# A change to a kernel

A Trainium2 kernel in raw Bass. Each change is traced through the code before it is run; then its result is given, and at the end why.

## The inputs

From the reference program:

~~~python
kernel_name = 'mk_xattn_ffn_d1_seqx_r8_b32f87'
~~~

The reference program's inputs, by name, type and shape:

~~~text
x: float32 [16, 128, 256]
ctx_2048: float32 [16, 128, 256]
L0_xattn_time_decay: float32 [256]
L0_xattn_time_first: float32 [256]
L0_ffn_Wg: float32 [16, 256]
L0_ffn_W1: float32 [16, 176, 256]
L0_ffn_W3: float32 [16, 176, 256]
L0_ffn_W2: float32 [16, 256, 176]
L0_ffn_Ws1: float32 [352, 256]
L0_ffn_Ws3: float32 [352, 256]
L0_ffn_Ws2: float32 [256, 352]
~~~

## The kernel

This version passes the check below. Parts that the changes do not touch are left out, as marked.

~~~python
from contextlib import ExitStack
import numpy as np
import concourse.bass as bass
from concourse import mybir
ALU = mybir.AluOpType
ACT = mybir.ActivationFunctionType
AX = mybir.AxisListType
F32 = mybir.dt.float32
F32R = mybir.dt.float32r
BF16 = mybir.dt.bfloat16
F16 = mybir.dt.float16
I32 = mybir.dt.int32
U32 = mybir.dt.uint32
P = 128
NB = 16
C = 256
NT = NB * P
E = 16
NS = 2
NG, GS = 4, 4
TOP, TOP_G = 4, 2
I = 176
IH = I // 2
GB = 4
G = NB // GB
N = GB * P
BLK = NT * TOP // P + E - 1
BW = BLK + 1
LATE = 9
LAST = 4
NEG = -1e38
EPS = 1e-5
PAD = 100000.0
def ds(start, size):
    return bass.ds(start, size)
def xattn_moe_kernel(nc, x, ctx, decay, first, wg, w13, w2, out):
    xhat_dram = nc.dram_tensor("xhat_rows", [NT, C], F32, kind="Internal").ap()
    pair_dram = nc.dram_tensor("pair_rows", [TOP * NT, C], F32, kind="Internal").ap()
# ... lines 39 to 42 left out
    with ExitStack() as stack:
        top = [(nc.sbuf_base + 63) // 64 * 64]
        def place(name, shape, dt, at=None):
            size = int(np.prod(shape[1:])) * mybir.dt.size(dt)
            size = (size + 31) // 32 * 32
            where = top if at is None else at
            t = nc.alloc_sbuf_tensor_at(name, shape, dt, offset=where[0])
            where[0] += size
            return t
        SL = NS + E
        here = [top[0]]
        w13_hi = place("w13_hi", [P, SL, 2, 2 * I], F32R)
        at_lo13 = [top[0]]
        w13_lo = place("w13_lo", [P, SL, 2, 2 * I], F32R)
        at_hi2 = [top[0]]
        w2_hi = place("w2_hi", [P, SL, 2, C], F32R)
        at_lo2 = [top[0]]
        w2_lo = place("w2_lo", [P, SL, 2, C], F32R)
        w13_raw = place("w13_raw", [P, SL, 2, 2 * I], F32, [at_lo13[0]])
        w2_raw = place("w2_raw", [P, SL, 2, C], F32, [at_lo2[0]])
        early13 = (SL - LATE) * 2 * 2 * I * 4
        early2 = (SL - LATE) * 2 * C * 4
        z1, z2 = [here[0] + early13], [at_lo13[0] + early13]
        z3, z4 = [at_hi2[0] + early2], [at_lo2[0] + early2]
# ... lines 67 to 78 left out
        wg_lo = place("wg_lo", [P, 2, E], F32R)
        logits = place("logits", [P, NB, E], F32)
        topv = place("topv", [P, NB, 8], F32)
        rows_in = place("rows_in", [P, BW], I32)
        rows_out = place("rows_out", [P, BW], I32)
        block_slot = place("block_slot", [1, BW], I32)
        before = place("before", [P, P], BF16)
# ... lines 86 to 101 left out
        num = place("num0", [P, N], F32, z2), place("num1", [P, N], F32, z4)
        xhat = place("xhat", [P, GB, C], F32, z3)
        den = place("den", [P, N], F32, z3)
        pp = place("pp0", [P, N + 1], F32, z3), place("pp1", [P, N + 1], F32, z3)
# ... lines 106 to 118 left out
        half_neg = place("half_neg", [P, GB], F32, z3)
        assert z1[0] <= here[0] + SL * 4 * I * 4 and z2[0] <= at_lo13[0] + SL * 4 * I * 4
        assert z3[0] <= at_hi2[0] + SL * 2 * C * 4 and z4[0] <= at_lo2[0] + SL * 2 * C * 4, z4
        last13, last2 = LAST * 4 * I * 4, LAST * 2 * C * 4
        t1 = [here[0] + SL * 4 * I * 4 - last13]
        onehot = place("onehot", [P, NB * TOP, E], F32, t1)
        cmp_gt = place("cmp_gt", [P, NB, E], F32, t1)
        score = place("score", [P, NB, E], F32, t1)
        masked = place("masked", [P, NB, E], F32, t1)
        t2 = [at_lo13[0] + SL * 4 * I * 4 - last13]
        picked = place("picked", [P, NB * TOP, E], F32, t2)
        cmp_eq = place("cmp_eq", [P, NB, E], F32, t2)
        total = place("total", [P, E, NB], F32, t2)
        pos = place("pos", [P, NB, E], F32, t2)
        RING = 16
        t3 = [at_hi2[0] + SL * 2 * C * 4 - last2]
        hot_q = place("hot_q", [P, RING, P], F16, t3)
        t4 = [at_lo2[0] + SL * 2 * C * 4 - last2]
        hot_blk = place("hot_blk", [P, RING, BW], F16, t4)
        listed = place("listed", [P, TOP, BW], F32, t1)
# ... lines 139 to 161 left out
        reset = place("reset", [P, E, NB], F32, t2)
        assert t1[0] <= here[0] + SL * 4 * I * 4 and t2[0] <= at_lo13[0] + SL * 4 * I * 4
        assert t3[0] <= at_hi2[0] + SL * 2 * C * 4 and t4[0] <= at_lo2[0] + SL * 2 * C * 4, (t3, t4)
        pairs_in = place("pairs_in", [P, TOP, NB, C], F32, [here[0]])
        pk = [stack.enter_context(nc.psum_tensor(f"bank{i}", [P, 512], F32)) for i in range(8)]
        def sem(name):
            return stack.enter_context(nc.semaphore(name))
        def need(eng, s, count):
            if not isinstance(count, int) or count > 0:
                eng.wait_ge(s, count)
        x_loaded = [sem(f"x_loaded{i}") for i in range(3)]
        ctx_loaded = [sem(f"ctx_loaded{i}") for i in range(2)]
        small_loaded = sem("small_loaded")
        CHUNKS = [(0, 2), (2, 5), (5, SL - LATE), (SL - LATE, SL - LAST), (SL - LAST, SL)]
# ... lines 176 to 185 left out
        kt_ready = sem("kt_ready")
        kT_ready, k_ready = sem("kT_ready"), sem("k_ready")
        pp_ready, d_raw, d_ready = sem("pp_ready"), sem("d_raw"), sem("d_ready")
        clamp_ready, exp_ready, kv_ready = sem("clamp_ready"), sem("exp_ready"), sem("kv_ready")
        kv_used = sem("kv_used")
        wkv_ready, yT_ready, x1_ready = sem("wkv_ready"), sem("yT_ready"), sem("x1_ready")
        xhat_ready = sem("xhat_ready")
        FF = {}
        for kind in ("s", "r"):
            for what in ("xT_ready", "xhi_ready", "xlo_ready", "h13_ready", "silu_ready", "h_ready", "hT_ready",
                         "hhi_ready", "hlo_ready", "y_ready"):
                FF[kind, what] = sem(f"{kind}_{what}")
        logits_ready, logits_copied, z_added, gated = sem("logits_ready"), sem("logits_copied"), sem("z_added"), sem("gated")
        wg_split = sem("wg_split")
        whi_ready, wlo_ready, wlo_last = sem("whi_ready"), sem("wlo_ready"), sem("wlo_last")
        vstep = sem("vstep")
        pstep = sem("pstep")
        shifted, scores_exp = sem("shifted"), sem("scores_exp")
        mask_ready, ranks_ready = sem("mask_ready"), sem("ranks_ready")
        hot_ready, hot_used, list_ready = sem("hot_ready"), sem("hot_used"), sem("list_ready")
        rows_ready, route_done = sem("rows_ready"), sem("route_done")
        gathered = [sem(f"gathered{i}") for i in range(4)]
        y_staged = sem("y_staged")
        scattered = [sem(f"scattered{i}") for i in range(2)]
        summed = sem("summed")
        block = stack.enter_context(nc.Block())
        HS = 2 * G
        UNITS = NB * NS
        def f32(ap):
            return ap.bitcast(F32)
        def first_part():
            done, allowed = [0], [0]
            def units(count):
                for _ in range(count):
                    if done[0] < allowed[0]:
                        yield "ffn", done[0]
                        done[0] += 1
            def router(g, b):
                if b < GB:
                    yield from units(NS * (GB * (g - 1) + b + 1) - done[0])
                yield "router", g, b
                if b:
                    allowed[0] = NS * (GB * g + b)
            yield from [("ln1", 0), ("key", 0), ("key", 1), ("max", 0), ("clamp", 0), ("max", 1), ("clamp", 1)]
            yield from [("ln1", 1), ("split", 0)]
            for s in range(HS):
                g, ahead, routed = s // 2, s + 2 < HS, s % 2 == 0 and s
                if ahead:
                    yield "key", s + 2
                yield "sums", s
                if s:
                    yield "x1", s - 1
                if s and s % 2 == 0:
                    yield "ln2", g - 1
                if routed:
                    yield from router(g - 1, 0)
                yield from units(1)
                if ahead:
                    yield "max", s + 2
                yield "ratio", s
                if routed:
                    yield from router(g - 1, 1)
                yield from units(1)
                if ahead:
                    yield "clamp", s + 2
                if s + 1 < SL - LATE:
                    yield "split", s + 1
                if routed:
                    yield from router(g - 1, 2)
                yield "recip", s
                if routed:
                    yield from router(g - 1, 3)
                yield from units(1)
                yield "wkv", s
                if routed:
                    yield from router(g - 1, 4)
                if s % 2 and g + 2 < G:
                    yield "ln1", g + 2
                yield from units(1)
            yield "x1", HS - 1
            yield "ln2", G - 1
            for b in range(GB + 1):
                yield from router(G - 1, b)
            allowed[0] = UNITS + 4
            for part in ("scores", "top", "mask", "ranks", "blocks", "places"):
                yield part,
                yield from units(1)
            for k in range(TOP):
                yield "lists", k
                yield from units(1)
            yield from units(UNITS)
        order = list(first_part())
        @block.sync
        def _(sp):
            def load_x(g):
                if g >= 3:
                    sp.wait_ge(x1_ready, 2 * (g - 2))
                sp.dma_start(x_in[:, g % 3], x_t[:, g * GB:(g + 1) * GB, :]).then_inc(x_loaded[g % 3], 16)
            def load_ctx(g):
                if g >= 2:
                    sp.wait_ge(kv_ready, 2 * (g - 1))
                sp.dma_start(v_in[:, g % 2], ctx[:, g]).then_inc(ctx_loaded[g % 2], 16)
            def load_weights(n):
                a, b = CHUNKS[n]
                sp.dma_start(w13_raw[:, a:b], w13[:, a:b]).then_inc(w_loaded[n], 16)
                sp.dma_start(w2_raw[0:IH, a:b], w2[:, a:b]).then_inc(w_loaded[n], 16)
            load_x(0)
            sp.dma_start(td[:], decay).then_inc(small_loaded, 16)
            sp.dma_start(tf[:], first).then_inc(small_loaded, 16)
            sp.dma_start(wg_raw[:], wg).then_inc(small_loaded, 16)
            load_ctx(0)
            load_x(1)
            load_weights(0)
            load_ctx(1)
            load_x(2)
            load_weights(1)
            load_weights(2)
            load_ctx(2)
            load_x(3)
            for g in range(G):
                sp.wait_ge(xhat_ready, GB * (g + 1))
                sp.dma_start(xhat_t[:, g * GB:(g + 1) * GB, :], xhat[:]).then_inc(xhat_stored, 16)
                if g == 0:
                    load_ctx(3)
# ... lines 310 to 325 left out
        def _(pool):
            steps_done = [0]
            def step(ins):
                steps_done[0] += 1
                ins.then_inc(pstep, 1)
                return steps_done[0]
# ... lines 332 to 350 left out
            def power(l, g, ready, done):
                pool.wait_ge(ready, g + 1)
                n = step(pool.tensor_scalar(vpe[:], mv[l][:, :, 1], EPS, None, ALU.add))
                pool.wait_ge(pstep, n)
                need(pool, (kt_ready, xhat_ready)[l], GB * g)
                n = step(pool.tensor_tensor(rstd[l][:], vpe[:], half_neg[:], ALU.pow))
                pool.wait_ge(pstep, n)
                n = step(pool.tensor_tensor(shift[l][:], mv[l][:, :, 0], rstd[l][:], ALU.mult))
                pool.wait_ge(pstep, n)
                pool.tensor_scalar(shift[l][:], shift[l][:], -1.0, None, ALU.mult).then_inc(done, 1)
            def split_lo(slot):
                pool.wait_ge(whi_ready, 2 * (slot + 1))
                pool.tensor_tensor(w13_lo[:, slot], w13_raw[:, slot], f32(w13_hi[:, slot]), ALU.subtract).then_inc(wlo_ready, 1)
                pool.tensor_tensor(w2_lo[0:IH, slot], w2_raw[0:IH, slot], f32(w2_hi[0:IH, slot]), ALU.subtract).then_inc(wlo_ready, 1)
            for what, *a in order:
                if what == "ln1":
                    power(0, a[0], mv1_ready, rstd1_ready)
                elif what == "ln2":
                    power(1, a[0], mv2_ready, rstd2_ready)
                elif what == "max":
                    s = a[0]
                    pool.wait_ge(pp_ready, s + 1)
# ... lines 373 to 375 left out
                    pool.memset(wkv_d[:, 0:N:P], NEG).then_inc(d_ready, 1)
                elif what == "clamp":
                    s = a[0]
                    pool.wait_ge(exp_ready, 2 * (s + 1))
                    pool.wait_ge(ctx_loaded[s // 2 % 2], 16 * (s // 4 + 1))
                    need(pool, kv_used, s - 1)
                    pool.tensor_tensor(kv[s % 2][:], clamp_pos[s % 2][:],
                                       v_in[:, s // 2 % 2, s % 2].unsqueeze(1).broadcast_to([P, 2, N]),
                                       ALU.mult).then_inc(kv_ready, 1)
                elif what == "split":
                    split_lo(a[0])
            for slot in range(SL - LATE, SL - LAST):
                split_lo(slot)
            pool.wait_ge(FF["s", "h13_ready"], UNITS)
            pool.wait_ge(xhat_stored, 16 * G)
            pool.wait_ge(rows_ready, 1)
            def gather(i):
                need(pool, FF["r", "xT_ready"], i - 3)
                pool.indirect_dma_start(g_rows[:, i % 4, :], None, xhat_dram,
                                        bass.IndirectOffsetOnAxis(ap=rows_in[:, i:i + 1].bitcast(U32), axis=0)
                                        ).then_inc(gathered[i % 4], 16)
            AHEAD = 10
# ... lines 398 to 402 left out
                pool.wait_ge(y_staged, i + 1)
                pool.indirect_dma_start(pair_dram, bass.IndirectOffsetOnAxis(ap=rows_out[:, i:i + 1].bitcast(U32), axis=0),
                                        y_rows[:, i % 2, :], None, bounds_check=TOP * NT - 1, oob_is_err=False
                                        ).then_inc(scattered[i % 2], 16)
        HT = pk[6], pk[3]
        YB = pk[7], pk[2]
        def run_blocks(eng, turn, head=None):
            LEAD, END = 7, BLK + 4
            rounds = (BLK - 2 - LEAD) // 4
            def single(i):
                if head:
                    head(None, i)
                turn(i, i % 4, lambda d: 0 <= i - d < BLK, None)
            for i in range(-2, LEAD):
                single(i)
            with eng.Fori(0, rounds) as m:
                if head:
                    head(m, 4 * m + LEAD)
                for u in range(LEAD, LEAD + 4):
                    turn(4 * m + u, u, lambda d: True, m)
            for i in range(LEAD + 4 * rounds, END):
                single(i)
        @block.scalar
        def _(act):
            act.wait_ge(small_loaded, 48)
            act.activation(wneg[:], td[:], ACT.Exp).then_inc(decay_exp, 1)
            act.activation(wg_hi[:], wg_raw[:], ACT.Copy).then_inc(wg_split, 1)
            def split_hi(slot):
                n = [n for n, (a, b) in enumerate(CHUNKS) if a <= slot < b][0]
                act.wait_ge(w_loaded[n], 32)
                act.activation(w13_hi[:, slot], w13_raw[:, slot], ACT.Copy).then_inc(whi_ready, 1)
                act.activation(w2_hi[0:IH, slot], w2_raw[0:IH, slot], ACT.Copy).then_inc(whi_ready, 1)
            def x_hi_part(kind, i, bank, free):
                act.wait_ge(FF[kind, "xT_ready"], i + 1)
                need(act, FF[kind, "h13_ready"], free)
                act.activation(x_hi[:, i % 2].rearrange("p c t -> p (c t)"), bank[:, 0:2 * P], ACT.Copy
                               ).then_inc(FF[kind, "xhi_ready"], 1)
            def scale_rows(l, b, dst, src, done):
                act.activation(dst, src, ACT.Identity, bias=shift[l][:, b:b + 1], scale=rstd[l][:, b:b + 1]
                               ).then_inc(done, 1)
            for what, *a in order:
                s = a[0] if a else None
                if what == "ln1":
                    act.wait_ge(rstd1_ready, s + 1)
                    need(act, kT_ready, 2 * s)
                    for b in range(GB):
                        scale_rows(0, b, k_t[:, b], x_in[:, s % 3, b], kt_ready)
                elif what == "ln2":
                    act.wait_ge(rstd2_ready, s + 1)
                    need(act, xhat_stored, 16 * s)
                    need(act, FF["s", "xT_ready"], GB * s)
                    for b in range(GB):
                        scale_rows(1, b, xhat[:, b], base[:, GB * s + b], xhat_ready)
                elif what == "key":
                    act.wait_ge(kT_ready, s + 1)
                    need(act, d_raw, s - 1)
                    act.activation(k_c[s % 2][:], pk[0][:], ACT.Copy).then_inc(k_ready, 1)
                elif what == "clamp":
                    act.wait_ge(d_ready, s + 1)
                    need(act, kv_used, s - 1)
                    for n, (over, under) in enumerate(((wdec, wneg), (uneg, tf))):
                        h_ = slice(s % 2, s % 2 + 1)
                        act.activation(clamp_pos[s % 2][:, n], wkv_d[:], ACT.Relu, bias=over[:, h_])
                        i = act.activation(clamp_neg[s % 2][:, n], wkv_d[:], ACT.Relu, bias=under[:, h_], scale=-1.0)
                    i.then_inc(clamp_ready, 1)
                    act.wait_ge(clamp_ready, s + 1)
                    act.activation(clamp_pos[s % 2][:], clamp_pos[s % 2][:], ACT.Exp, scale=-1.0).then_inc(exp_ready, 1)
                    act.activation(clamp_neg[s % 2][:], clamp_neg[s % 2][:], ACT.Exp, scale=-1.0).then_inc(exp_ready, 1)
                elif what == "split":
                    split_hi(s)
                elif what == "router":
                    g, b = a
                    if b < GB:
                        t = GB * g + b
                        act.wait_ge(FF["s", "xT_ready"], t + 1)
                        need(act, FF["s", "h13_ready"], 2 * (t - GB + 1))
                        act.activation(s_x_hi[:, b].rearrange("p c t -> p (c t)"), pk[7][:, 0:2 * P], ACT.Copy
                                       ).then_inc(FF["s", "xhi_ready"], 1)
                    else:
                        act.wait_ge(logits_ready, GB * (g + 1))
                        act.activation(logits[:, GB * g:GB * (g + 1)], pk[0][:, 0:GB * E].rearrange("p (b e) -> p b e", e=E),
                                       ACT.Copy).then_inc(logits_copied, GB)
                elif what == "ffn":
                    n = s
                    if n < UNITS:
                        act.wait_ge(FF["s", "h13_ready"], n + 1)
                        need(act, FF["s", "hT_ready"], n - 3)
                        act.activation(h[:, n % 4], pk[4 + n % 2][:, 0:I], ACT.Tanh, scale=0.5).then_inc(FF["s", "silu_ready"], 1)
                    w = n - 2
                    if 0 <= w < UNITS:
                        act.wait_ge(FF["s", "hT_ready"], w + 1)
                        need(act, FF["s", "y_ready"], w - 1)
                        act.activation(h_hi[0:IH, w % 2].rearrange("p c t -> p (c t)"), HT[w % 2][0:IH, 0:2 * P],
                                       ACT.Copy).then_inc(FF["s", "hhi_ready"], 1)
                elif what == "scores":
                    act.wait_ge(shifted, 1)
                    act.activation(score[:], masked[:], ACT.Exp).then_inc(scores_exp, 1)
                elif what == "blocks":
                    for slot in range(SL - LATE, SL - LAST):
                        split_hi(slot)
            for slot in range(SL - LAST, SL):
                split_hi(slot)
            act.wait_ge(FF["s", "y_ready"], UNITS)
            def x_part(i, u):
                act.wait_ge(FF["r", "xT_ready"], i + 1)
                need(act, FF["r", "h13_ready"], i - 1)
                act.activation(x_hi[:, u % 2].rearrange("p c t -> p (c t)"), pk[u % 2][:, 0:2 * P], ACT.Copy
                               ).then_inc(FF["r", "xhi_ready"], 1)
            def turn(i, u, has, m):
                if has(0):
                    act.wait_ge(FF["r", "h13_ready"], i + 1)
                    need(act, FF["r", "hT_ready"], i - 3)
                    act.activation(h[:, u % 4], pk[4 + u % 2][:, 0:I], ACT.Silu).then_inc(FF["r", "silu_ready"], 1)
                if has(-2):
                    x_part(i + 2, u + 2)
                if has(2):
                    act.wait_ge(FF["r", "hT_ready"], i - 1)
                    need(act, FF["r", "y_ready"], i - 3)
                    act.activation(h_hi[0:IH, u % 2].rearrange("p c t -> p (c t)"), HT[u % 2][0:IH, 0:2 * P],
                                   ACT.Copy).then_inc(FF["r", "hhi_ready"], 1)
                if has(4):
                    act.wait_ge(FF["r", "y_ready"], i - 3)
                    need(act, scattered[u % 2], 16 * (i // 2 - 2 if m is None else 2 * m + u // 2 - 2))
                    act.activation(y_rows[:, u % 2], YB[u % 2][:, 0:C], ACT.Copy).then_inc(y_staged, 1)
            run_blocks(act, turn)
        @block.tensor
        def _(pe):
            pe.wait_ge(consts_ready, 7)
            def x_turn(kind, i, bank, rows):
                for c in range(2):
                    t = pe.transpose(bank[:, c * P:(c + 1) * P], rows[:, c * P:(c + 1) * P], ident[:])
                t.then_inc(FF[kind, "xT_ready"], 1)
            def products(out_, left_hi, left_lo, right_hi, right_lo):
                for c in range(2):
                    for n, (a, b) in enumerate(((left_hi, right_hi), (left_hi, right_lo), (left_lo, right_hi))):
                        m = pe.matmul(out_, a(c), b(c), start=(c == 0 and n == 0), stop=(c == 1 and n == 2))
                return m
            def h_turn(kind, b, bank):
                for c in range(2):
                    t = pe.transpose(bank[0:IH, c * P:(c + 1) * P], h[:, b, c * IH:(c + 1) * IH], ident[:])
                t.then_inc(FF[kind, "hT_ready"], 1)
            for what, *a in order:
                s = a[0] if a else None
                if what == "key":
                    pe.wait_ge(kt_ready, GB * (s // 2 + 1))
                    need(pe, k_ready, s)
                    need(pe, logits_copied, GB * ((s - 3) // 2))
                    for b in range(GB):
                        t = pe.transpose(pk[0][:, b * P:(b + 1) * P], k_t[:, b, (s % 2) * P:(s % 2 + 1) * P], ident[:])
                    t.then_inc(kT_ready, 1)
                elif what == "wkv":
                    pe.wait_ge(wkv_ready, s + 1)
                    need(pe, x1_ready, s)
                    for b in range(GB):
                        t = pe.transpose(pk[2][:, b * P:(b + 1) * P], num[s % 2][:, b * P:(b + 1) * P], ident[:])
                    t.then_inc(yT_ready, 1)
                elif what == "router":
                    g, b = a
                    t = GB * g + b
                    if b < GB:
                        pe.wait_ge(xhat_ready, t + 1)
                        need(pe, FF["s", "xlo_ready"], t)
                        x_turn("s", t, pk[7], xhat[:, b])
                    if b:
                        t -= 1
                        pe.wait_ge(FF["s", "xlo_ready"], t + 1)
                        pe.wait_ge(wg_split, 2)
                        if b == 1:
                            pe.wait_ge(k_ready, min(2 * g + 5, HS))
                        for c in range(2):
                            for m, (l, r) in enumerate(((s_x_hi, wg_hi), (s_x_hi, wg_lo), (s_x_lo, wg_hi), (s_x_lo, wg_lo))):
                                m_ = pe.matmul(pk[0][:, (b - 1) * E:b * E], l[:, b - 1, c], r[:, c],
                                               start=(c == 0 and m == 0), stop=(c == 1 and m == 3))
                        m_.then_inc(logits_ready, 1)
                elif what == "ffn":
                    n = s
                    if n < UNITS:
                        if n == 0:
                            pe.wait_ge(wlo_ready, 4)
                        need(pe, FF["s", "h_ready"], n - 1)
                        b = n // 2 % GB
                        products(pk[4 + n % 2][:, 0:2 * I], lambda c: s_x_hi[:, b, c], lambda c: s_x_lo[:, b, c],
                                 lambda c: w13_hi[:, n % 2, c], lambda c: w13_lo[:, n % 2, c]
                                 ).then_inc(FF["s", "h13_ready"], 1)
                    w = n - 4
                    if w >= 0:
                        pe.wait_ge(FF["s", "hlo_ready"], w + 1)
                        if w % 2 == 0:
                            need(pe, z_added, w // 2)
                        k = 0
                        for c in range(2):
                            for l, r in ((h_hi, w2_hi), (h_hi, w2_lo), (h_lo, w2_hi)):
                                m = pe.matmul(pk[1][:, 0:C], l[0:IH, w % 2, c], r[0:IH, w % 2, c],
                                              start=(w % 2 == 0 and k == 0), stop=(w % 2 == 1 and k == 5))
                                k += 1
                        m.then_inc(FF["s", "y_ready"], 1)
                    w = n - 2
                    if 0 <= w < UNITS:
                        pe.wait_ge(FF["s", "h_ready"], w + 1)
                        need(pe, FF["s", "hlo_ready"], w - 1)
                        h_turn("s", w % 4, HT[w % 2])
                elif what == "ranks":
                    pe.wait_ge(mask_ready, 1)
                    pe.matmul(pk[0][:, 0:NB * E], before[:], mask_bf[:], start=True, stop=True)
                    pe.matmul(pk[2][:, 0:NB * E], ones[:], mask_bf[:], start=True, stop=True).then_inc(ranks_ready, 1)
                elif what == "lists":
                    for j in range(NB):
                        n = s * NB + j
                        pe.wait_ge(hot_ready, n + 1)
                        pe.matmul(pk[7][:, s * BW:(s + 1) * BW], hot_q[:, n % RING], hot_blk[:, n % RING],
                                  start=(j == 0), stop=(j == NB - 1)).then_inc(hot_used, 1)
            pe.wait_ge(z_added, NB)
            pe.wait_ge(rows_ready, 1)
            pe.wait_ge(wlo_ready, 2 * (SL - LAST))
            pe.wait_ge(wlo_last, 2 * LAST)
            slots = {}
            def head(m, i):
                count = 4 if m is not None else 1
                for stage, at in (("first", i), ("second", i - 4)):
                    if m is None and not 0 <= at < BLK:
                        continue
                    ap = block_slot[0:1, at:at + 1] if m is None else block_slot[0:1, ds(at, count)]
                    _, got = nc.values_load_multi_w_load_instructions(
                        ap, engines=(mybir.EngineType.PE,), min_val=NS, max_val=SL - 1,
                        skip_runtime_bounds_check_because="clamped when computed")
                    slots[stage] = got
            def turn(i, u, has, m):
                n = 0 if m is None else u - 7
                if has(-2):
                    pe.wait_ge(gathered[(u + 2) % 4], 16 * ((i + 2) // 4 + 1 if m is None else m + (u + 2) // 4 + 1))
                    need(pe, FF["r", "xlo_ready"], i + 1)
                    x_turn("r", i, pk[u % 2], g_rows[:, (u + 2) % 4])
                if has(0):
                    slot = slots["first"][n]
                    pe.wait_ge(FF["r", "xlo_ready"], i + 1)
                    need(pe, FF["r", "h_ready"], i - 1)
                    products(pk[4 + u % 2][:, 0:2 * I], lambda c: x_hi[:, u % 2, c], lambda c: x_lo[:, u % 2, c],
                             lambda c: w13_hi[:, ds(slot, 1), c], lambda c: w13_lo[:, ds(slot, 1), c]
                             ).then_inc(FF["r", "h13_ready"], 1)
# ... lines 642 to 654 left out
        def _(dve):
            done = [0]
            def step(ins):
                done[0] += 1
                ins.then_inc(vstep, 1)
                return done[0]
            def after(n):
                dve.wait_ge(vstep, n)
# ... lines 663 to 678 left out
            def norm_stats(l, src, ready):
                for b in range(GB):
                    dve.bn_stats(stats[:, b], src(b)).then_inc(stats_ready, 1)
                counts[0] += GB
                dve.wait_ge(stats_ready, counts[0])
                for b in range(GB):
                    i = dve.bn_aggr(mv[l][:, b], stats[:, b])
                i.then_inc(ready, 1)
            counts = [0]
            def x_lo_part(kind, i, lo, hi, bank):
                dve.wait_ge(FF[kind, "xhi_ready"], i + 1)
                dve.tensor_tensor(lo.rearrange("p c t -> p (c t)"), bank[:, 0:2 * P],
                                  f32(hi).rearrange("p c t -> p (c t)"), ALU.subtract
                                  ).then_inc(FF[kind, "xlo_ready"], 1)
            def h_lo_part(kind, i, u, bank):
                dve.wait_ge(FF[kind, "hhi_ready"], i + 1)
                dve.tensor_tensor(h_lo[0:IH, u % 2].rearrange("p c t -> p (c t)"), bank[0:IH, 0:2 * P],
                                  f32(h_hi[0:IH, u % 2]).rearrange("p c t -> p (c t)"), ALU.subtract
                                  ).then_inc(FF[kind, "hlo_ready"], 1)
            mark = {}
            def ffn(n):
                u = n - 1
                if 0 <= u < UNITS:
                    dve.wait_ge(FF["s", "silu_ready"], u + 1)
                    bank = pk[4 + u % 2]
                    dve.scalar_tensor_tensor(h[:, u % 4], h[:, u % 4], 1.0, bank[:, 0:I], ALU.add, ALU.mult).then_inc(gated, 1)
                w = n - 3
                if 0 <= w < UNITS:
                    h_lo_part("s", w, w, HT[w % 2])
                if 0 <= u < UNITS:
                    dve.wait_ge(gated, u + 1)
                    dve.tensor_tensor(h[:, u % 4], h[:, u % 4], bank[:, I:2 * I], ALU.mult).then_inc(FF["s", "h_ready"], 1)
                if n >= 6 and n % 2 == 0:
                    add_z((n - 6) // 2)
            def add_z(t):
                dve.wait_ge(FF["s", "y_ready"], 2 * t + 2)
                dve.scalar_tensor_tensor(base[:, t], pk[1][:, 0:C], 0.5, base[:, t], ALU.mult, ALU.add).then_inc(z_added, 1)
            def recurrence(what, s):
                g = s // 2
                if what == "max":
                    dve.wait_ge(k_ready, s + 1)
                    need(dve, d_raw, s - 1)
                    dve.tensor_tensor_scan(pp[s % 2][:, 1:N + 1], decay_row[:, s % 2], k_c[s % 2][:], NEG,
                                           ALU.add, ALU.max).then_inc(pp_ready, 1)
                pos_, neg_, kv_ = clamp_pos[s % 2], clamp_neg[s % 2], kv[s % 2]
                if what == "sums":
                    dve.wait_ge(exp_ready, 2 * (s + 1))
                    mark["b"] = step(dve.tensor_tensor_scan(bb[:, 1:N + 1], neg_[:, 0], pos_[:, 0], 0.0, ALU.mult, ALU.add))
                    dve.wait_ge(kv_ready, s + 1)
                    mark["a"] = step(dve.tensor_tensor_scan(aa[:, 1:N + 1], neg_[:, 0], kv_[:, 0], 0.0, ALU.mult, ALU.add))
                elif what == "ratio":
                    after(mark["b"])
                    b2 = step(dve.tensor_tensor(den[:], neg_[:, 1], bb[:, 0:N], ALU.mult))
                    after(mark["a"])
                    need(dve, yT_ready, s - 1)
                    a2 = step(dve.tensor_tensor(num[s % 2][:], neg_[:, 1], aa[:, 0:N], ALU.mult))
                    after(b2)
                    mark["b"] = step(dve.tensor_tensor(den[:], den[:], pos_[:, 1], ALU.add))
                    after(a2)
                    dve.tensor_tensor(num[s % 2][:], num[s % 2][:], kv_[:, 1], ALU.add).then_inc(kv_used, 1)
                elif what == "recip":
                    after(mark["b"])
                    mark["b"] = step(dve.reciprocal(den[:], den[:]))
                elif what == "wkv":
                    after(mark["b"])
                    dve.wait_ge(kv_used, s + 1)
                    dve.tensor_tensor(num[s % 2][:], num[s % 2][:], den[:], ALU.mult).then_inc(wkv_ready, 1)
                elif what == "x1":
                    dve.wait_ge(yT_ready, s + 1)
                    cols = slice(s % 2 * P, (s % 2 + 1) * P)
                    dve.tensor_tensor(base[:, GB * g:GB * (g + 1), cols], pk[2][:].rearrange("p (b c) -> p b c", b=GB),
                                      x_in[:, g % 3, :, cols], ALU.add).then_inc(x1_ready, 1)
            def norms(what, g):
                if what == "ln1":
                    dve.wait_ge(x_loaded[g % 3], 16 * (g // 3 + 1))
                    need(dve, rstd1_ready, g)
                    norm_stats(0, lambda b: x_in[:, g % 3, b], mv1_ready)
                else:
                    dve.wait_ge(x1_ready, 2 * g + 2)
                    need(dve, rstd2_ready, g)
                    norm_stats(1, lambda b: base[:, GB * g + b], mv2_ready)
            def bc(ap, shape):
                return ap.broadcast_to(shape)
            def scores():
                dve.wait_ge(logits_copied, NB)
                n = step(dve.tensor_reduce(tmax[:], logits[:], AX.X, ALU.max))
                after(n)
                dve.tensor_tensor(masked[:], logits[:], bc(tmax[:].unsqueeze(2), [P, NB, E]), ALU.subtract).then_inc(shifted, 1)
                dve.wait_ge(scores_exp, 1)
                n = step(dve.tensor_reduce(tsum[:], score[:], AX.X, ALU.add))
# ... lines 769 to 772 left out
                after(n)
                n = step(dve.tensor_reduce(grp[:], score[:].rearrange("p j (g e) -> p (j g) e", g=NG), AX.X, ALU.max))
                after(n)
                gv = grp[:].rearrange("p (j g) -> p j g", g=NG)
                one = bc(gv.unsqueeze(3), [P, NB, NG, NG])
                other = bc(gv.unsqueeze(2), [P, NB, NG, NG])
                def v4(t):
                    return t[:].rearrange("p j (g h) -> p j g h", g=NG)
# ... lines 781 to 797 left out
            def top_():
                for j in range(NB):
                    n = step(dve.max(topv[:, j], masked[:, j]))
                for j in range(NB):
                    after(n - NB + 1 + j)
                    m = step(dve.max_index(topi[:, j], topv[:, j], masked[:, j]))
                after(m)
            def mask():
                n = step(dve.tensor_copy(posk[:].rearrange("p (j k) -> p j k", k=TOP), topi[:, :, 0:TOP]))
                after(n)
                n = step(dve.tensor_tensor(onehot[:], bc(iota_row[:, 0:E].unsqueeze(1), [P, NB * TOP, E]),
                                           bc(posk[:].unsqueeze(2), [P, NB * TOP, E]), ALU.is_equal))
                after(n)
                oh = onehot[:].rearrange("p (j k) e -> p j e k", k=TOP)
                with nc.allow_low_precision(reason="counts of 0 or 1"):
                    dve.tensor_reduce(mask_bf[:].rearrange("p (j e) -> p j e", e=E), oh, AX.X, ALU.add).then_inc(mask_ready, 1)
            def ranks():
                n = step(dve.memset(reset[:], 1.0))
                after(n)
                step(dve.memset(reset[:, :, 0], 0.0))
                dve.wait_ge(ranks_ready, 1)
                n = step(dve.tensor_copy(total[:], pk[2][:, 0:NB * E].rearrange("p (j e) -> p e j", e=E)))
                after(n)
                flat = "p e j -> p (e j)"
                n = step(dve.tensor_tensor_scan(cmp_gt[:].rearrange(flat), reset[:].rearrange(flat), total[:].rearrange(flat), 0.0,
                                                ALU.mult, ALU.add))
                after(n)
            def blocks():
                counts_ = cmp_gt[:][:, :, NB - 1]
                n = step(dve.tensor_tensor(cmp_eq[:], bc(counts_.unsqueeze(2), [P, E, NB]), bc(steps[:].unsqueeze(1), [P, E, NB]), ALU.is_gt))
                after(n)
                n = step(dve.tensor_reduce(nblk[:], cmp_eq[:], AX.X, ALU.add))
                after(n)
                n = step(dve.tensor_tensor_scan(bend[:], ones[:, 0:E], nblk[:], 0.0, ALU.mult, ALU.add))
                after(n)
                n = step(dve.tensor_tensor(bstart[:], bend[:], nblk[:], ALU.subtract))
                m = step(dve.tensor_tensor(picked[0:1, 0:BW // 2],
                                           bc(iota_row[0:1, 0:BW // 2].unsqueeze(2), [1, BW // 2, E]),
                                           bc(bend[0:1].unsqueeze(1), [1, BW // 2, E]), ALU.is_ge))
                after(m)
                m = step(dve.tensor_reduce(slotf[:, 0:BW // 2], picked[0:1, 0:BW // 2], AX.X, ALU.add))
                after(m)
                m = step(dve.tensor_tensor(picked[0:1, 0:BW // 2],
                                           bc(iota_row[0:1, BW // 2:BW].unsqueeze(2), [1, BW // 2, E]),
                                           bc(bend[0:1].unsqueeze(1), [1, BW // 2, E]), ALU.is_ge))
                after(m)
                m = step(dve.tensor_reduce(slotf[:, BW // 2:BW], picked[0:1, 0:BW // 2], AX.X, ALU.add))
                after(m)
                m = step(dve.tensor_scalar(slotf[:], slotf[:], float(E - 1), float(NS), ALU.min, ALU.add))
                after(m)
                m = step(dve.tensor_copy(block_slot[:], slotf[:]))
            def places():
                m = step(dve.tensor_tensor(cmp_gt[:], cmp_gt[:], total[:], ALU.subtract))
                after(m)
                m = step(dve.tensor_tensor(pos[:], pk[0][:, 0:NB * E].rearrange("p (j e) -> p j e", e=E),
                                           cmp_gt[:].rearrange("p e j -> p j e"), ALU.add))
                after(m)
                m = step(dve.scalar_tensor_tensor(pos[:], bc(bstart[:].unsqueeze(1), [P, NB, E]), float(P), pos[:], ALU.mult, ALU.add))
                after(m)
                m = step(dve.tensor_tensor(picked[:].rearrange("p (j k) e -> p j k e", k=TOP),
                                           onehot[:].rearrange("p (j k) e -> p j k e", k=TOP),
                                           bc(pos[:].unsqueeze(2), [P, NB, TOP, E]), ALU.mult))
                after(m)
                m = step(dve.tensor_reduce(posk[:], picked[:], AX.X, ALU.add))
                after(m)
                m = step(dve.tensor_copy(posi[:], posk[:]))
                after(m)
                step(dve.tensor_scalar(blki[:], posi[:], 7, None, ALU.arith_shift_right))
                m = step(dve.tensor_scalar(placei[:], posi[:], P - 1, None, ALU.bitwise_and))
                after(m)
                step(dve.tensor_copy(blkf[:], blki[:]))
                m = step(dve.tensor_copy(placef[:], placei[:]))
                after(m)
            def lists(k):
                for j in range(NB):
                    n = k * NB + j
                    at = j * TOP + k
                    need(dve, hot_used, n - RING + 1)
                    dve.tensor_scalar(hot_q[:, n % RING], iota_row[:], placef[:, at:at + 1], None, ALU.is_equal)
                    dve.tensor_scalar(hot_blk[:, n % RING], iota_row[:, 0:BW], blkf[:, at:at + 1], token_1[:, j:j + 1],
                                      ALU.is_equal, ALU.mult).then_inc(hot_ready, 1)
            def rows():
                dve.wait_ge(hot_used, NB * TOP)
                n = step(dve.tensor_copy(listed[:].rearrange("p k b -> p (k b)"), pk[7][:, 0:TOP * BW]))
                after(n)
                step(dve.tensor_scalar(filled[:], listed[:], 0.5, None, ALU.is_gt))
                n = step(dve.tensor_reduce(tok[:], listed[:].rearrange("p k b -> p b k"), AX.X, ALU.add))
                after(n)
                a1 = step(dve.scalar_tensor_tensor(kth[:], filled[:, 2], 2.0, filled[:, 1], ALU.mult, ALU.add))
                step(dve.tensor_scalar(empty[:], tok[:], 0.5, PAD, ALU.is_lt, ALU.mult))
                a2 = step(dve.tensor_scalar(rows_f[:], tok[:], -1.0, 0.0, ALU.add, ALU.max))
                after(a2)
                a2 = step(dve.tensor_copy(rows_in[:], rows_f[:]))
                after(a1)
                a1 = step(dve.scalar_tensor_tensor(kth[:], filled[:, 3], 3.0, kth[:], ALU.mult, ALU.add))
                after(a1)
                a1 = step(dve.scalar_tensor_tensor(kth[:], kth[:], float(NT), tok[:], ALU.mult, ALU.add))
                after(a1)
                a1 = step(dve.scalar_tensor_tensor(kth[:], kth[:], -1.0, empty[:], ALU.add, ALU.add))
                after(a1)
                a1 = step(dve.tensor_copy(rows_out[:], kth[:]))
                after(a1)
                dve.sem_inc(rows_ready, 1)
                dve.sem_inc(route_done, 1)
            for what, *a in order:
                if what in ("ln1", "ln2"):
                    norms(what, a[0])
                elif what == "router":
                    g, b = a
                    if b < GB:
                        x_lo_part("s", GB * g + b, s_x_lo[:, b], s_x_hi[:, b], pk[7])
                elif what == "ffn":
                    ffn(a[0])
                elif what == "lists":
                    lists(a[0])
                    if a[0] == TOP - 1:
                        rows()
                elif what == "scores":
                    scores()
                elif what == "top":
                    top_()
                elif what == "mask":
                    mask()
                elif what == "ranks":
                    ranks()
                elif what == "blocks":
                    blocks()
                elif what == "places":
                    places()
                elif what not in ("key", "split", "clamp"):
                    recurrence(what, a[0])
            add_z(NB - 1)
            for slot in range(SL - LAST, SL):
                dve.wait_ge(whi_ready, 2 * (slot + 1))
                dve.tensor_tensor(w13_lo[:, slot], w13_raw[:, slot], f32(w13_hi[:, slot]), ALU.subtract).then_inc(wlo_last, 1)
                dve.tensor_tensor(w2_lo[0:IH, slot], w2_raw[0:IH, slot], f32(w2_hi[0:IH, slot]), ALU.subtract).then_inc(wlo_last, 1)
            def turn(i, u, has, m):
                if has(-1):
                    x_lo_part("r", i + 1, x_lo[:, (u + 1) % 2], x_hi[:, (u + 1) % 2], pk[(u + 1) % 2])
                if has(1):
                    dve.wait_ge(FF["r", "silu_ready"], i)
                    dve.tensor_tensor(h[:, (u - 1) % 4], h[:, (u - 1) % 4], pk[4 + (u - 1) % 2][:, I:2 * I], ALU.mult
                                      ).then_inc(FF["r", "h_ready"], 1)
                if has(3):
                    h_lo_part("r", i - 3, u - 3, HT[(u - 3) % 2])
            run_blocks(dve, turn)
            dve.wait_ge(z_added, NB)
            last = {}
            for n_ in range(NB // 2):
                dve.wait_ge(pairs_loaded[n_], 16 * TOP)
                for k in range(TOP):
                    for j in (2 * n_, 2 * n_ + 1):
                        if k:
                            after(last[j])
                        i = dve.scalar_tensor_tensor(base[:, j], pairs_in[:, k, j], topv[:, j, k:k + 1], base[:, j],
                                                     ALU.mult, ALU.add)
                        if k == TOP - 1:
                            i.then_inc(summed, 1)
                        else:
                            last[j] = step(i)
_INS = ["x", "ctx", "decay", "first", "wg", "w13", "w2"]
def kernel(x, ctx_2048, L0_xattn_time_decay, L0_xattn_time_first, L0_ffn_Wg, L0_ffn_W1, L0_ffn_W3, L0_ffn_W2,
           L0_ffn_Ws1, L0_ffn_Ws3, L0_ffn_Ws2):
    import concourse.bacc as _bacc
    from concourse.bass_utils import run_bass_kernel_spmd as _run
    a = {k: np.asarray(t) for k, t in dict(x=x, ctx=ctx_2048, decay=L0_xattn_time_decay, first=L0_xattn_time_first,
                                           wg=L0_ffn_Wg, w1=L0_ffn_W1, w3=L0_ffn_W3, w2=L0_ffn_W2, s1=L0_ffn_Ws1,
                                           s3=L0_ffn_Ws3, s2=L0_ffn_Ws2).items()}
    w1 = np.concatenate([a["s1"].reshape(NS, I, C), a["w1"]])
    w3 = np.concatenate([a["s3"].reshape(NS, I, C), a["w3"]])
    w2 = np.concatenate([a["s2"].reshape(C, NS, I).transpose(1, 0, 2), a["w2"]])
    w13 = np.concatenate([w1, w3], axis=1)
# ... lines 970 to 979 left out
    for name in _INS:
        t = np.ascontiguousarray(arrays[name])
        data[f"in_{name}_dram"] = t
        args.append(nc.dram_tensor(f"in_{name}_dram", t.shape, mybir.dt.from_np(t.dtype), kind="ExternalInput").ap())
    o = nc.dram_tensor("out_0_dram", (NB, P, C), F32, kind="ExternalOutput").ap()
# ... lines 985 to 988 left out
~~~

## The check

Each version is built for the chip and then run in the instruction-level simulator with its race detector on. The run must end, and the outputs must be finite and agree with the reference within bounds. A version can fail by a data race, a semaphore race, a deadlock, NaN or inf, wrong values, a read of memory that it has not written, or a refusal by the build. The simulator fills memory that was never written with NaN and refuses most reads of bytes that still belong to an earlier tile.

## Change 1, to the kernel above

~~~diff
--- before.py
+++ after.py
@@ -226,44 +226,47 @@
                 yield "router", g, b
                 if b:
                     allowed[0] = NS * (GB * g + b)
-            yield from [("ln1", 0), ("key", 0), ("key", 1), ("max", 0), ("clamp", 0), ("max", 1), ("clamp", 1)]
-            yield from [("ln1", 1), ("split", 0)]
+            yield from [("ln1", 0), ("kt", 0), ("key", 0), ("key", 1), ("max", 0), ("clamp", 0), ("max", 1), ("clamp", 1)]
+            yield from [("ln1", 1), ("kt", 1), ("split", 0)]
             for s in range(HS):
-                g, ahead, routed = s // 2, s + 2 < HS, s % 2 == 0 and s
+                g, odd, ahead = s // 2, s % 2, s + 2 < HS
                 if ahead:
                     yield "key", s + 2
                 yield "sums", s
                 if s:
                     yield "x1", s - 1
-                if s and s % 2 == 0:
+                if g and not odd:
                     yield "ln2", g - 1
-                if routed:
-                    yield from router(g - 1, 0)
-                yield from units(1)
+                if g and odd:
+                    yield from router(g - 1, 1)
                 if ahead:
                     yield "max", s + 2
+                if s + 1 < SL - LATE:
+                    yield "split", s + 1
+                yield from units(1)
                 yield "ratio", s
-                if routed:
-                    yield from router(g - 1, 1)
+                if odd and g + 2 < G:
+                    yield "ln1", g + 2
+                if g and odd:
+                    yield from router(g - 1, 2)
                 yield from units(1)
                 if ahead:
                     yield "clamp", s + 2
-                if s + 1 < SL - LATE:
-                    yield "split", s + 1
-                if routed:
-                    yield from router(g - 1, 2)
                 yield "recip", s
-                if routed:
+                if g and not odd:
+                    yield "xhat", g - 1
+                if g and odd:
                     yield from router(g - 1, 3)
+                if odd and g + 2 < G:
+                    yield "kt", g + 2
                 yield from units(1)
                 yield "wkv", s
-                if routed:
-                    yield from router(g - 1, 4)
-                if s % 2 and g + 2 < G:
-                    yield "ln1", g + 2
+                if g:
+                    yield from router(g - 1, 4 * odd)
                 yield from units(1)
             yield "x1", HS - 1
             yield "ln2", G - 1
+            yield "xhat", G - 1
             for b in range(GB + 1):
                 yield from router(G - 1, b)
             allowed[0] = UNITS + 4
@@ -442,12 +445,12 @@
                                ).then_inc(done, 1)
             for what, *a in order:
                 s = a[0] if a else None
-                if what == "ln1":
+                if what == "kt":
                     act.wait_ge(rstd1_ready, s + 1)
                     need(act, kT_ready, 2 * s)
                     for b in range(GB):
                         scale_rows(0, b, k_t[:, b], x_in[:, s % 3, b], kt_ready)
-                elif what == "ln2":
+                elif what == "xhat":
                     act.wait_ge(rstd2_ready, s + 1)
                     need(act, xhat_stored, 16 * s)
                     need(act, FF["s", "xT_ready"], GB * s)
@@ -480,7 +483,7 @@
                                        ).then_inc(FF["s", "xhi_ready"], 1)
                     else:
                         act.wait_ge(logits_ready, GB * (g + 1))
-                        act.activation(logits[:, GB * g:GB * (g + 1)], pk[0][:, 0:GB * E].rearrange("p (b e) -> p b e", e=E),
+                        act.activation(logits[:, GB * g:GB * (g + 1)], pk[7][:, 2 * P:2 * P + GB * E].rearrange("p (b e) -> p b e", e=E),
                                        ACT.Copy).then_inc(logits_copied, GB)
                 elif what == "ffn":
                     n = s
@@ -546,7 +549,6 @@
                 if what == "key":
                     pe.wait_ge(kt_ready, GB * (s // 2 + 1))
                     need(pe, k_ready, s)
-                    need(pe, logits_copied, GB * ((s - 3) // 2))
                     for b in range(GB):
                         t = pe.transpose(pk[0][:, b * P:(b + 1) * P], k_t[:, b, (s % 2) * P:(s % 2 + 1) * P], ident[:])
                     t.then_inc(kT_ready, 1)
@@ -558,22 +560,21 @@
                     t.then_inc(yT_ready, 1)
                 elif what == "router":
                     g, b = a
-                    t = GB * g + b
-                    if b < GB:
-                        pe.wait_ge(xhat_ready, t + 1)
-                        need(pe, FF["s", "xlo_ready"], t)
-                        x_turn("s", t, pk[7], xhat[:, b])
                     if b:
-                        t -= 1
+                        t = GB * g + b - 1
                         pe.wait_ge(FF["s", "xlo_ready"], t + 1)
                         pe.wait_ge(wg_split, 2)
-                        if b == 1:
-                            pe.wait_ge(k_ready, min(2 * g + 5, HS))
                         for c in range(2):
                             for m, (l, r) in enumerate(((s_x_hi, wg_hi), (s_x_hi, wg_lo), (s_x_lo, wg_hi), (s_x_lo, wg_lo))):
-                                m_ = pe.matmul(pk[0][:, (b - 1) * E:b * E], l[:, b - 1, c], r[:, c],
+                                m_ = pe.matmul(pk[7][:, 2 * P + (b - 1) * E:2 * P + b * E], l[:, b - 1, c], r[:, c],
                                                start=(c == 0 and m == 0), stop=(c == 1 and m == 3))
                         m_.then_inc(logits_ready, 1)
+                    if b < GB:
+                        t = GB * g + b
+                        pe.wait_ge(xhat_ready, t + 1)
+                        if b == 0:
+                            need(pe, logits_copied, GB * g)
+                        x_turn("s", t, pk[7], xhat[:, b])
                 elif what == "ffn":
                     n = s
                     if n < UNITS:
@@ -924,7 +925,7 @@
                     blocks()
                 elif what == "places":
                     places()
-                elif what not in ("key", "split", "clamp"):
+                elif what not in ("kt", "key", "clamp", "xhat", "split"):
                     recurrence(what, a[0])
             add_z(NB - 1)
             for slot in range(SL - LAST, SL):
~~~

### Trace

1. The diff, in order.
   - `first_part`: the ACT halves of `ln1` and `ln2` become items `kt` and `xhat`. `split` moves before `ratio`, and `ln1(g+2)` after it. Router trips for group g-1 spread over s=2g (b=0) and s=2g+1 (b=1..4).
   - ACT: two branches are renamed. The logits copy reads `pk[7][:, 256:320]` instead of `pk[0][:, 0:64]`.
   - PE `key`: the `logits_copied` wait goes.
   - PE `router`: logits products come first, into bank 7, then the transpose. The `xlo_ready` wait before the transpose and the `k_ready` wait at b==1 go; at b==0 a wait on `logits_copied >= GB*g` appears.
   - DVE: the exclusion tuple gains `kt` and `xhat`.

2. Are all items dispatched? Pool still runs `power` on `ln1`/`ln2`, DVE runs `norms` on them, ACT runs `kt`/`xhat`, and PE has no branch for either. DVE skips both new names, so neither reaches `recurrence`. The sequence is one shared list; a cycle needs an item that waits on a later one.

3. Generated order. s=0: key 2, sums 0, max 2, split 1, ratio 0, clamp 2, recip 0, wkv 0. s=1: key 3, sums 1, x1 0, max 3, split 2, ratio 1, ln1 2, clamp 3, recip 1, kt 2, wkv 1. s=2: key 4, sums 2, x1 1, ln2 0, max 4, split 3, ratio 2, clamp 4, recip 2, xhat 0, wkv 2, router(0,0). s=3 has router(0,1) to (0,4), ln1 3 and kt 3. After the loop come x1 7, ln2 3, xhat 3 and router(3,0..4).

4. Is `k_t` safe with a later `kt`? kt(2) waits `kT_ready >= 4`; keys 2 and 3 stand earlier, at s=0 and s=1. Key 4 waits `kt_ready >= 12`, met by kt(2). kt(3) waits 6, met by keys 4 and 5; key 6 at s=4 waits 16, met. Each wait points backwards.

5. Could `rstd`/`shift` be overwritten before the delayed ACT reads? `power` waits `need(pool, (kt_ready, xhat_ready)[l], GB * g)` before `rstd`. ln1(3) waits `kt_ready >= 12`, after all of kt(2). ln2(1) at s=4 waits `xhat_ready >= 4`, from xhat(0) at s=2. `mv[l]` is held by DVE's `need(dve, rstd1_ready, g)` and its `rstd2_ready` twin; the increment of each comes from Pool's last op, which follows the waited read of `mv`. `vpe` is rewritten only after its reader passed the `pstep` wait.

6. Buffers of the delayed readers. `x_in[:, 0]` is reloaded for g=3 after `x1_ready >= 2`; x1(1) follows key 1, hence kt(0). `base[:, t]` is read by `scale_rows` and rewritten by `add_z(t)`, which needs `y_ready`, hence the transpose of t, hence `xhat_ready >= t+1`. `xhat` is rewritten in xhat(1) after `xT_ready >= 4` and `xhat_stored >= 16`; router(0,3) is at s=3 and xhat(1) at s=4. Every read is covered.

7. Does the sync queue stall? Chunks 0 to 2 are issued before any wait, so split 1 at s=0 up to split 8 at s=7 find their loads. load_ctx(2) waits `kv_ready >= 2` and load_x(3) `x1_ready >= 2` (s=2), before ln1 3 at s=3. load_ctx(3) follows the store of xhat group 0, produced at s=2 and wanted by clamp 6 at s=4. Lines 310 to 325, with the late loads, are left out.

8. Bank 7, first trips. router(0,0): PE waits `xhat_ready >= 1`; the copied wait is `need` of 0; transposes fill columns 0..255. ACT reads them into `s_x_hi`, then DVE into `s_x_lo`, giving `xlo_ready` 1. router(0,1): PE waits `xlo_ready >= 1`, so both readers are finished, writes logits at 256..271, then transposes t=1. Could the transpose meet a reader now that its own wait is gone? For b>0 the wait just above is the same value, t. For b=0, g=1, the preceding router(0,4) waited `xlo_ready >= 4`. Equivalent.

9. Could the ACT logits copy collide with PE in bank 7? After router(0,4) `logits_ready` is 4, ACT reads 256..319 and adds 4 to `logits_copied`. PE next touches bank 7 in router(1,0), behind `logits_copied >= 4`. Middle, g=2: 8. Last, g=3: 12; its final copy brings 16. The `lists` matmuls (columns 0..319) come behind `hot_ready`, which DVE raises only after `scores` waited `logits_copied >= NB`. No same-bank access is concurrent.

10. Does sharing the bank break accumulation? A first matmul clears written bits of the whole 2 KiB bank but not data, by the Trainium skill's PSUM page. Each logits group is eight consecutive matmuls, start at c=0,m=0 and closed at c=1,m=3; no transpose falls inside. Transposed values were consumed before the clear, and finished logits lose only bits. Width: 256+4*16=320 of 512.

11. The removed `k_ready` and `logits_copied` waits guarded bank 0, where logits no longer go. Keys keep `need(pe, k_ready, s)`. `ranks` writes bank 0 behind `mask_ready`; DVE had passed `max` 7 with `k_ready >= 8`. Bank 2 there is past x1 7 on DVE, in order.

12. Unit accounting. router(1,0) requests up to 2 units; `allowed` is 8 after router(0,4). Block t overwrites `s_x_hi[:, b]` after `h13_ready >= 2*(t-3)`, and `units` placed at least that many before it. A unit of block t appears only after router b+1, where PE waited `xlo_ready >= t+1`. For g=0 the range is negative, hence empty. Unit 0 waits `wlo_ready >= 4`, from splits 0 and 1. The last `units(UNITS)` still brings the total to 36.

13. The recurrence: clamp(s+2) needs `kv_used >= s+1`, from ratio(s), still before it. max(s+2) follows clamp(s+1), which read `wkv_d`; part of Pool's max is left out, yet that relative order is as before. ratio(s) needs `yT_ready >= s-1`, from earlier wkv items. `stats` is still used alternately by ln2 then ln1 on DVE, in order, and before each reuse DVE passes a wait that covers the earlier `bn_aggr`.

14. Weighing: no item waits forward, and each removed wait is replaced or moot. The riskiest new access is the logits region inside bank 7, between transposes and two readers; `pe.wait_ge(FF["s", "xlo_ready"], t + 1)` and `need(pe, logits_copied, GB * g)` put PE's writes there behind those readers. The unseen late-load waits are the remaining doubt. The forecast is a pass.

Verdict before the run: it passes the check (chance of passing: 88 in 100).

### Result

The version passed the check.

## Why change 1 passed

A near version failed with a data race:

~~~text
PsumBankConflict: PSUM bank conflict (core 0): Activation READ(bank7) and the earlier PE WRITE(bank7) both use PSUM bank 7, partitions 0-31, and nothing orders them: the earlier instruction is PE instruction #48 and engine Activation is only synchronized with PE instructions through #40.
Prior Instruction I-1795 :  PE Matmult out=[dt.float32@bank7_set+256:[[512, 128], [1, 16]]] in=[dt.float32r@wg_lo_66_set+16:[[32, 128], [1, 16]], dt.float32r@s_x_lo_57_set+128:[[1024, 128], [1, 128]]] start_tensor_calc=False stop_tensor_calc=True tile_size=(128, 128) tile_position=(0, 0)  update:S[logits_ready]++1
[cut]
~~~

From that version to this one:

~~~diff
--- before.py
+++ after.py
@@ -561,15 +561,8 @@
                 elif what == "router":
                     g, b = a
-                    t = GB * g + b
-                    if b < GB:
-                        pe.wait_ge(xhat_ready, t + 1)
-                        need(pe, FF["s", "xlo_ready"], t)
-                        x_turn("s", t, pk[7], xhat[:, b])
                     if b:
-                        t -= 1
+                        t = GB * g + b - 1
                         pe.wait_ge(FF["s", "xlo_ready"], t + 1)
                         pe.wait_ge(wg_split, 2)
-                        if b == 1:
-                            need(pe, logits_copied, GB * g)
                         for c in range(2):
                             for m, (l, r) in enumerate(((s_x_hi, wg_hi), (s_x_hi, wg_lo), (s_x_lo, wg_hi), (s_x_lo, wg_lo))):
@@ -577,4 +570,10 @@
                                                start=(c == 0 and m == 0), stop=(c == 1 and m == 3))
                         m_.then_inc(logits_ready, 1)
+                    if b < GB:
+                        t = GB * g + b
+                        pe.wait_ge(xhat_ready, t + 1)
+                        if b == 0:
+                            need(pe, logits_copied, GB * g)
+                        x_turn("s", t, pk[7], xhat[:, b])
                 elif what == "ffn":
                     n = s
~~~

The riskiest access is the logits group at `pk[7][:, 2 * P + (b - 1) * E:2 * P + b * E]`, in the bank where `x_turn` puts the transposes that ACT and DVE read. The passing version issues the products for t-1 before the transpose of t. ACT reads the transpose of t only after `act.wait_ge(FF["s", "xT_ready"], t + 1)`, and that increment sits on a PE instruction behind the products. One wait therefore orders ACT after both PE writes. On the other side, `pe.wait_ge(FF["s", "xlo_ready"], t + 1)` puts the products after the ACT and DVE reads of the previous transpose.

The near version transposed t first, raised `xT_ready`, and then ran the products. ACT's wait was met by the transpose, so its read of bank 7 had no order against the products that followed. The message shows this: the PE write is at `bank7_set+256`, one block's last product with `update:S[logits_ready]++1`, PE #48, while ACT is synchronized only through #40. The gap of eight is exactly one block's products. The rule, in the message and in the Trainium skill's PSUM page, goes by bank and quadrant, so disjoint columns do not help.

Each group's logits copy is covered by `logits_ready` before it, and after it by `need(pe, logits_copied, GB * g)` at b == 0 of the next group or, for the last group, by the `hot_ready` wait of step 9.

On a chip. No chip run of this version is shown, and a pass in the simulator leaves that open.

The trace in hindsight. The forecast was right. Step 8 decided the PE side: `xlo_ready` before the products, with both readers finished. It never states why ACT's read of transpose t is ordered after the products of t-1, which is the swap that the near version lacks; step 9's "No same-bank access is concurrent" rests partly on that unstated order. Step 12 is loose in "router(1,0) requests up to 2 units": `units(NS * (GB * (g - 1) + b + 1) - done[0])` with g=1, b=0 gives 2 - done[0], and the `units(1)` calls have by then issued units 0 to 3 in s=3 and 4 to 6 in s=4, so the request is 2 - 7, negative, and issues nothing. The order is unharmed. Step 13 is false in "used alternately": the order on DVE is ln1 0, 1, 2, ln2 0, ln1 3, ln2 1, 2, 3; that before each reuse DVE passes a wait that covers the earlier `bn_aggr` still holds. Steps 7 and 13 leave unseen lines open (late loads, part of Pool's `max`); the pass settles both for the checker.

To carry over. When matmul output moves into a PSUM bank that other engines read, check for every read that the semaphore it waits on is raised after all earlier-needed PE writes to that bank, whichever columns they touch. Swapping the transpose and the products on PE changes what that one semaphore covers.
